# A change to a kernel

A Trainium2 kernel in raw Bass. Each change is traced through the code before it is run; then its result is given, and at the end why.

## The inputs

The reference program's inputs, by name, type and shape:

~~~text
L0_attn_x: float32 [8, 512, 256]
L0_attn_qw: float32 [256, 256]
L0_attn_qb: float32 [256]
L0_attn_kw: float32 [256, 256]
L0_attn_vw: float32 [256, 256]
L0_attn_vb: float32 [256]
L0_attn_ow: float32 [256, 256]
L0_attn_ob: float32 [256]
L0_attn_lna_w: float32 [256]
L0_attn_lnb_w: float32 [256]
L0_attn_lnc_w: float32 [16]
L0_attn_lnd_w: float32 [16]
L0_attn_lqw: float32 [16, 16]
L0_attn_lqb: float32 [16]
L0_attn_lkw: float32 [16, 16]
L0_attn_lkb: float32 [16]
L0_attn_lvw: float32 [16, 16]
L0_attn_lvb: float32 [16]
L0_ffn_router_weight: float32 [32, 256]
L0_ffn_router_bias: float32 [32]
L0_ffn_gate_w: float32 [32, 128, 256]
L0_ffn_up_w: float32 [32, 128, 256]
L0_ffn_down_w: float32 [32, 256, 128]
L0_ffn_shared_gate_w: float32 [256, 256]
L0_ffn_shared_up_w: float32 [256, 256]
L0_ffn_shared_down_w: float32 [256, 256]
~~~

## The kernel

This version passes the check below. Parts that the changes do not touch are left out, as marked.

~~~python
import itertools
from contextlib import ExitStack
import numpy as np
import concourse.bass as bass
from concourse import mybir
F32 = mybir.dt.float32
BF16 = mybir.dt.bfloat16
I32 = mybir.dt.int32
U16 = mybir.dt.uint16
U32 = mybir.dt.uint32
ALU = mybir.AluOpType
ACT = mybir.ActivationFunctionType
AX = mybir.AxisListType
P = 128
BATCH, CTX, D = 8, 512, 256
HEADS, HD = 16, 16
ROWS = 16
TOKENS = BATCH * CTX
TT = TOKENS // P
REST = (CTX - ROWS) // ROWS
E, I, TOPK = 32, 128, 4
GROUPS, GSIZE, TOPG = 4, 8, 2
PAIRS = TOKENS * TOPK
KC = D // P
# ... lines 25 to 29 left out
CAP = TOKENS + P
SPARE = E * CAP
CAP_TILES = CAP // P
USED_MOST = (PAIRS + E * (P - 1)) // P
GROUPS_OF_TILES = [(1, 5), (5, 9), (9, 17), (17, 25), (25, 32)]
PARTS = [(1, 9), (9, 17), (17, 32)]
# ... lines 36 to 42 stand in the diff
PART = 11
LATER = [(a, a + PART) for a in range(FIXED, USED_MOST, PART)]
assert LATER[-1][1] == USED_MOST
# ... lines 46 to 54 stand in the diff
SHARED = TT // 2
UNITS = []
for _q in range(SHARED // 2):
    _a, _b = 2 * _q, 2 * _q + 1
    _last = [("down", _a - 2), ("down", _a - 1)] if _q else []
    if _q < SHARED // 2 - 1:
        UNITS += [("gate", _a), *_last, ("up", _a), ("gate", _b), ("up", _b)]
# ... lines 62 to 91 stand in the diff
FIRST_ROWS = D + E
ROW_AT = {}
for _name, _n in ROW_PARTS:
# ... lines 95 to 103 left out
def build_program(nc, x, qkvo, gate_up, down, sh_gate_up, sh_down, router, rows, cols, local, out,
                  tokens_dram, pairs_dram):
    ctx = ExitStack()
    with ctx:
        def sb(name, shape, dt=F32):
            return ctx.enter_context(nc.sbuf_tensor(name, shape, dt))
        def sem(name):
            return ctx.enter_context(nc.semaphore(name))
        two_banks = [ctx.enter_context(nc.psum_tensor(f"two_banks{i}", [P, 2, 512], F32)) for i in range(4)]
        bank = [two_banks[i // 2][:, i % 2, :] for i in range(8)]
        gu_w = sb("gu_w", [P, E, KC, 2 * I])
# ... lines 115 to 118 left out
        slots_dram = nc.dram_tensor("slots_dram", (SPARE + P, ROW), F32).ap()
        gu_flat = gu_w[:, :].rearrange("p e c i -> p (e c i)")
# ... lines 121 to 125 left out
        def by_expert(first, k):
            at = first + sum(spans[:k])
            return routed[:, at:at + spans[k]].rearrange("p (e t) -> p e t", e=E)
# ... lines 129 to 135 stand in the diff
        ident = sb("ident", [P, P])
# ... lines 137 to 143 left out
        wts = sb("wts", [P, TT, TOPK])
        slot_i = sb("slot_i", [P, TT * TOPK], I32)
# ... lines 146 to 152 stand in the diff
        def row(name):
# ... lines 154 to 157 left out
        work = routing[:, 4 * TT * E:].rearrange("p (m n) -> p m n", m=3)
        def piece(k, n=1):
# ... lines 160 to 164 left out
        def att(k, n=1):
            return scratch[:, 2 * TT * E + TT * E // 2 + k * D:2 * TT * E + TT * E // 2 + (k + n) * D]
        work_flat = work[:, :, :].rearrange("p m n -> p (m n)")
        def att_w(k, n=1):
# ... lines 169 to 176 stand in the diff
        iota_g = sb("iota_g", [P, GROUPS])
        iota_u = sb("iota_u", [P, 2])
        ecol = sb("ecol", [P, 8])
        loopb = sb("loopb", [P, 26 * D])
        def lb(k, n=1):
            return loopb[:, k * D:(k + n) * D]
        xg = lb(0, 17)[:, 0:RING * (D + 4)].rearrange("p (r d) -> p r d", d=D + 4)
        more = work[:, 1:3, :].rearrange("p a n -> p (a n)")
        yb = [more[:, k * D:(k + 1) * D] for k in range(OUTS)]
        silu = att(0).rearrange("p (r n) -> p r n", r=2)
        hid = att(1).rearrange("p (r n) -> p r n", r=2)
        hidT = att(2).rearrange("p (r n) -> p r n", r=2)
# ... lines 189 to 195 stand in the diff
        att_mem_b = dn_w[:, 16:18, :].rearrange("p e d -> p (e d)")
# ... lines 197 to 203 left out
        ones_f = lb(23, 3)[:, 4 * P:5 * P]
        at_a, at_b, at_c = att(0), att(1), att(2)
        at_d = sb("at_d", [P, D])[:, :]
        inT = att(3, 2).rearrange("p (m c t) -> p m c t", m=2, c=KC)
        at_T = att(5).rearrange("p (c t) -> p c t", c=KC)
        prob = att_w(0, 2)
        probT = att_w(2, 2).rearrange("p (j t) -> p j t", j=4)
        att_out = att_w(8, 3).rearrange("p (i n) -> p i n", i=3)
        q_cur = att_w(11).rearrange("p (c t) -> p c t", c=KC)
# ... lines 213 to 224 left out
        gu_in = [sem(f"gu_in{h}") for h in range(2)]
        dn_in = [sem(f"dn_in{h}") for h in range(2)]
        shared_w_in = sem("shared_w_in")
        blank_made = sem("blank_made")
        blanked = sem("blanked")
# ... lines 230 to 234 left out
        xn_turned = sem("xn_turned")
# ... lines 236 to 246 left out
        blanks_known = sem("blanks_known")
        spare_made = sem("spare_made")
        slots_ready = sem("slots_ready")
        staged = sem("staged")
        moved = [sem(f"moved{r}") for r in range(RING)]
        ecol_ready = sem("ecol_ready")
        table_turned = sem("table_turned")
        tables_ready = sem("tables_ready")
# ... lines 255 to 266 left out
        up_done = sem("up_done")
# ... lines 268 to 271 left out
        pair_added = sem("pair_added")
# ... lines 273 to 280 left out
        early_turn_ps = [bank[0][:, 0:D].rearrange("p (c t) -> p c t", c=KC),
                         bank[7][:, 0:D].rearrange("p (c t) -> p c t", c=KC)]
# ... lines 283 to 289 stand in the diff
        logit_0_ps = bank[7][:, D:D + E]
# ... lines 291 to 298 left out
        def _(sp):
            sp.dma_start(x_sb[:, 0, :], x[:, 0:ROWS, :]).then_inc(att_x_in, 16)
            sp.dma_start(row_sb[:, 0:FIRST_ROWS], rows[:, 0:FIRST_ROWS].to_broadcast([P, FIRST_ROWS])).then_inc(ob_in, 16)
            for g, (a, b) in enumerate(GROUPS_OF_TILES):
                sp.dma_start(x_sb[:, a:b, :].rearrange("p j d -> p (j d)"),
                             x_rest[:, :, (a - 1) * D:(b - 1) * D]).then_inc(x_in[g], 16)
                if g == 0:
                    sp.dma_start(rt_w[:, :, :], router).then_inc(router_in, 16)
            sp.dma_start(row_sb[:, FIRST_ROWS:], rows[:, FIRST_ROWS:].to_broadcast([P, ROW_LEN - FIRST_ROWS])
                         ).then_inc(small_in, 16)
            sp.dma_start(sgu_w[:, :, :, :], sh_gate_up).then_inc(shared_w_in, 16)
            sp.dma_start(sdn_w[:, :, :], sh_down).then_inc(shared_w_in, 16)
# ... lines 311 to 356 stand in the diff
                rows_at.clear()
# ... lines 358 to 361 left out
            sp.wait_ge(parts_scattered, 1)
            def store(a, b):
                if a == 0:
                    sp.dma_start(out[:, 0:ROWS, :], x_sb[:, 0, :]).then_inc(stored, 16)
# ... lines 366 to 368 left out
            for n in range(TT):
                if n >= LOADS:
                    sp.wait_ge(tile_summed, n - LOADS + 1)
# ... lines 372 to 382 left out
        def _(pool):
            made = [0]
            def const(ins):
                made[0] += 1
                ins.then_inc(consts_made, 1)
                pool.wait_ge(consts_made, made[0])
            const(pool.memset(half[:, :], -0.5))
            const(pool.memset(ident[:, :], 0.0))
            const(pool.affine_select(ident[:, :], ident[:, :], [[-1, P]], ALU.not_equal, 1.0, base=0,
                                     channel_multiplier=1))
# ... lines 393 to 400 left out
            for mask, n, width in ((head_mask, HEADS // 2, HD), (quad_mask, 4, 32)):
                const(pool.memset(mask[:, :], 1.0))
                const(pool.affine_select(mask[:, :], mask[:, :], [[-width, n]], ALU.is_ge, 0.0, base=0,
# ... lines 404 to 412 stand in the diff
                q = batch_mask[32 * g:32 * g + 32]
                const(pool.affine_select(q[:, 0, :], q[:, 0, :], [[0, ROWS]], ALU.is_ge, MASKED, base=ROWS - 1,
                                         channel_multiplier=-1))
                const(pool.affine_select(q[:, 1, :], q[:, 1, :], [[0, ROWS]], ALU.is_ge, MASKED, base=-ROWS,
                                         channel_multiplier=1))
# ... lines 418 to 424 left out
            const(pool.iota(pair_ids[:, :], [[1, TT * TOPK]], base=0, channel_multiplier=TT * TOPK))
            const(pool.affine_select(lower[:, :], ones_b[:, :], [[1, P]], ALU.is_gt, 0.0, base=0,
# ... lines 427 to 432 stand in the diff
            assert made[0] == N_CONSTS
            for what in ROOTS[3:]:
                inverse_root(what)
# ... lines 436 to 442 stand in the diff
                pool.wait_ge(staged, 2 * n + 2)
                for k in range(TOPK):
                    r = n % MOVES * TOPK + k
                    at = t * TOPK + k
                    pool.indirect_dma_start(out=slots_dram,
                                            out_offset=bass.IndirectOffsetOnAxis(ap=slot_i[:, at:at + 1], axis=0),
                                            in_=xg[:, r, 0:ROW], in_offset=None).then_inc(moved[r], 16)
                    pool.memset(pause[:, n * TOPK + k:n * TOPK + k + 1], 0.0)
            def scatter(u):
                pool.wait_ge(y_ready, u + 1)
                pool.indirect_dma_start(out=pairs_dram,
                                        out_offset=bass.IndirectOffsetOnAxis(
                                            ap=xg[:, u % RING, D:ROW].bitcast(I32), axis=0),
                                        in_=yb[u % OUTS], in_offset=None, bounds_check=PAIRS - 1,
# ... lines 457 to 463 stand in the diff
                    scatter(u)
# ... lines 465 to 469 left out
        def _(act):
            act.dma_start(col_sb[:, :], cols).then_inc(attw_in, 16)
            act.dma_start(local_sb[:, :, :], local).then_inc(attw_in, 16)
            def normalise(n, t):
                if n >= 4:
                    act.wait_ge(xn_turned, n - 3)
# ... lines 476 to 498 left out
            def units(a, b):
                for unit, j in UNITS[a:b]:
                    if unit == "gate":
                        act.wait_ge(gate_done, j + 1)
                        wait_if(act, pair_hid_ready, j)
                        act.activation(pair_silu, gate_ps, ACT.Silu).then_inc(pair_silu_done, 1)
                    elif unit == "down":
                        act.wait_ge(pair_y_done, j + 1)
                        act.activation(pair_kept_in[j], pair_y_ps.rearrange("p i d -> p (i d)"), ACT.Copy
                                       ).then_inc(pair_kept, 1)
# ... lines 509 to 527 left out
            for step in range(ATT_STEPS):
# ... lines 529 to 544 left out
                if step + 1 in LOGIT_STEPS:
                    act.wait_ge(att_pe, step + 1)
                    act.activation(at_T[:, :, :].rearrange("p c t -> p (c t)"), att_ps[1][:, 0:D], ACT.Copy
                                   ).then_inc(att_ready, 1)
                if step - 1 in LOGIT_STEPS:
                    act.wait_ge(att_pe, step + 1)
# ... lines 551 to 556 left out
            units(BEFORE_TURN, BEFORE_LOGITS)
            load_table(ACT.Sigmoid)
# ... lines 559 to 572 stand in the diff
            def gate(u):
                act.wait_ge(gu_done, u + 1)
                wait_if(act, hid_ready, u - 1)
                act.activation(silu[:, u % 2, 0:I], bank[2 + u % 2][:, 0:I], ACT.Silu).then_inc(silu_done, 1)
# ... lines 577 to 584 stand in the diff
                keep_x(a + 1)
# ... lines 586 to 590 left out
                        keep_y(u - 2)
# ... lines 592 to 598 stand in the diff
        def _(pe):
            pe.wait_ge(consts_made, 3)
            def turn(n):
# ... lines 602 to 607 left out
                ins.then_inc(xn_turned, 1)
            def logits(n, o):
                pe.wait_ge(xnT_ready, n + 1)
                for c in range(KC):
                    ins = pe.matmul(o, xnT[:, n, c, :], rt_w[:, c, :], start=(c == 0), stop=(c == KC - 1),
                                    skip_group_check=True)
                ins.then_inc(logits_done, 1)
            def logits_of_tile(n):
                part, at = [(k, n + 1 - a) for k, (a, b) in enumerate(PARTS) if a <= n + 1 < b][0]
                logits(n, logit_ps[part][:, at * E:(at + 1) * E])
            def rank(part):
                pe.wait_ge(hot_ready, part + 1)
                if part < len(PARTS):
                    a, b = PARTS[part]
                    pe.matmul(rank_ps[part], ones_b[:, :], prefix[part][:, :, 0:b - a].rearrange("p e t -> p t e"), start=True,
# ... lines 623 to 631 stand in the diff
                ins.then_inc(rank_done, 1)
            for n in range(TT - 1):
# ... lines 634 to 638 left out
                if n == RANK_EARLY:
                    pe.wait_ge(consts_made, N_CONSTS)
# ... lines 641 to 647 left out
            def units(a, b):
                for unit, j in UNITS[a:b]:
                    if unit == "gate":
                        if j == 0:
                            pe.wait_ge(shared_w_in, 32)
                        wait_if(pe, pair_silu_done, j)
                        if j == SHARED - 2:
                            pe.wait_ge(xnT_ready, TT)
                        gate_or_up(j, sgu_w[:, :, :, 0:I], gate_ps).then_inc(gate_done, 1)
                    elif unit == "up":
                        wait_if(pe, pair_hid_ready, j)
                        gate_or_up(j, sgu_w[:, :, :, I:2 * I], up_ps).then_inc(up_done, 1)
                    else:
                        q, h = divmod(j, 2)
                        pe.wait_ge(pair_hid_ready, 2 * q + 2)
                        if j == 0:
                            pe.wait_ge(scores_done, len(PARTS))
                        wait_if(pe, pair_kept, j)
                        for i in range(2):
                            for m in range(2):
                                t = (2 * h + i) * P
# ... lines 669 to 674 stand in the diff
                step[0] += 1
# ... lines 676 to 681 stand in the diff
            for m, src in enumerate((at_a, at_b)):
# ... lines 683 to 757 left out
            logits(TT - 1, logit_0_ps)
# ... lines 759 to 769 stand in the diff
                for c in range(KC):
                    ins = pe.transpose(turn_ps[u % 2][:, c, :], xg[:, u % RING, c * P:(c + 1) * P], ident[:, :])
                ins.then_inc(x_turned, 1)
            def gate_up_of(u, eid):
# ... lines 774 to 780 stand in the diff
                wait_if(pe, hid_ready, u - 1)
# ... lines 782 to 785 left out
            def turn_hid(u):
                pe.wait_ge(hid_ready, u + 1)
                wait_if(pe, hidT_ready, u - 1)
                pe.transpose(bank[4 + u % 2][:, 0:P], hid[:, u % 2, 0:I], ident[:, :]).then_inc(hid_turned, 1)
            def down_of(u, eid):
                pe.wait_ge(hidT_ready, u + 1)
                if u == 0:
                    pe.wait_ge(dn_in[0], 16)
                    pe.wait_ge(dn_in[1], 16)
                    pe.wait_ge(pair_kept, SHARED)
# ... lines 796 to 800 left out
            def part(a, end):
                ids = {}
                def load_ids(u):
# ... lines 804 to 810 stand in the diff
                load_ids(a)
                turn_x(a)
                load_ids(a + 1)
# ... lines 814 to 823 stand in the diff
                turn_hid(end - 1)
# ... lines 825 to 830 left out
        def _(dve):
            done = [0]
            def seq(ins):
                done[0] += 1
                ins.then_inc(dve_seq, 1)
                dve.wait_ge(dve_seq, done[0])
# ... lines 837 to 873 left out
            def chosen(a, b, nth, work):
# ... lines 875 to 919 left out
                masked = work[:, 0, 0:n * E].rearrange("p (t e) -> p t e", e=E)
# ... lines 921 to 926 stand in the diff
                    k = nth - 1
# ... lines 928 to 934 left out
            def slots_of(a, b, nth, counts, start, chosen_of):
                n = b - a
                placed_ab = placed3[:, a:b]
                dve.wait_ge(rank_done, nth)
# ... lines 939 to 944 left out
                seq(ins)
# ... lines 946 to 951 stand in the diff
                                                                                   hot[k][:, :, 1:].rearrange("p e t -> p t e")))
                      for k in range(len(PARTS))]
            pieces.append(itertools.chain(chosen(0, 1, len(PARTS) + 1, work),
                                          slots_of(0, 1, len(PARTS) + 1, rank_ps[-1], next_slot,
# ... lines 956 to 964 stand in the diff
            def units(a, b):
                for unit, j in UNITS[a:b]:
                    if unit == "up":
                        q, m = divmod(j, 2)
                        dve.wait_ge(pair_silu_done, j + 1)
                        dve.wait_ge(up_done, j + 1)
                        wait_if(dve, pair_y_done, 2 * q)
                        dve.tensor_tensor(pair_hid[:, m, :], pair_silu, up_ps, ALU.mult).then_inc(pair_hid_ready, 1)
            def add_pairs(where, at):
                for j in ADD_AT.get((where, at), []):
                    dve.wait_ge(pair_kept, j + 1)
                    dve.wait_ge(staged, 2 * (2 * j + 2))
                    if j < SHARED - 1:
                        x_of = x_sb[:, 2 * j + 1:2 * j + 3, :].rearrange("p t d -> p (t d)")
                        dve.tensor_tensor(x_of, x_of, pair_kept_in[j], ALU.add).then_inc(pair_added, 1)
                    else:
                        dve.tensor_tensor(x_sb[:, TT - 1, :], x_sb[:, TT - 1, :], pair_kept_in[j][:, 0:D], ALU.add)
                        seq(dve.tensor_tensor(x_sb[:, 0, :], x_sb[:, 0, :], pair_kept_in[j][:, D:], ALU.add))
                        dve.sem_inc(pair_added, 1)
            def from_pe():
                pes[0] += 1
                for step in range(ahead[0], pes[0]):
                    units(*UNITS_FROM[step:step + 2])
# ... lines 988 to 995 stand in the diff
                pes[0] += 1
# ... lines 997 to 1014 left out
            dve.wait_ge(consts_made, N_CONSTS)
            seq(dve.memset(hot[0][:, :, 0], 0.0))
            next_of(0)
            shifts(*GROUPS_OF_TILES[3])
            for _ in range(4):
                next_of(0)
            add_bias(4)
            for _ in range(2):
                next_of(0)
# ... lines 1024 to 1027 left out
            dve.scalar_tensor_tensor(shift[:, a:b], mv[:, a:b, 0:1].rearrange("p t a -> p (t a)"), -1.0,
                                     rstd[:, a:b], ALU.mult, ALU.mult).then_inc(norm_ready, 1)
# ... lines 1030 to 1138 left out
            seq(dve.tensor_scalar(var_e[:, 0:1], mv[:, 0, 1:2], EPS, None, ALU.add))
            newton(rstd[:, 0:1], var_e[:, 0:1], hst[:, 6, 0:1])
            dve.scalar_tensor_tensor(shift[:, 0:1], mv[:, 0, 0:1], -1.0, rstd[:, 0:1], ALU.mult, ALU.mult
                                     ).then_inc(norm_ready, 1)
            units(UNITS_FROM[-1], BEFORE_LOGITS)
            unit = BEFORE_LOGITS
            for _ in range(4):
                next_of(3)
# ... lines 1147 to 1178 stand in the diff
                h, part = divmod(part, 3 * TOPK + 2)
                a, b = HALVES[h]
                k, op = divmod(part, 3)
                if k < TOPK and op == 0:
                    seq(dve.tensor_tensor(tmp3[:, a:b], placed3[:, a:b], top8[:, a:b, k:k + 1].to_broadcast([P, b - a, E]),
                                          ALU.is_equal))
                elif k < TOPK and op == 1:
                    seq(dve.tensor_tensor(tmp3[:, a:b], tmp3[:, a:b], sc3[:, a:b], ALU.mult))
                elif k < TOPK:
                    seq(dve.tensor_reduce(wts[:, a:b, k:k + 1], tmp3[:, a:b], AX.X, ALU.add))
                elif op == 0:
                    seq(dve.tensor_reduce(sum4[:, a:b], wts[:, a:b, :], AX.X, ALU.add))
                    seq(dve.tensor_scalar(sum4[:, a:b], sum4[:, a:b], 1e-20, None, ALU.add))
                else:
                    seq(dve.reciprocal(sum4[:, a:b], sum4[:, a:b]))
                    seq(dve.tensor_scalar(sum4[:, a:b], sum4[:, a:b], ROUTE_SCALE, None, ALU.mult))
                    seq(dve.tensor_tensor(wts[:, a:b, :], wts[:, a:b, :],
                                          sum4[:, a:b].unsqueeze(2).to_broadcast([P, b - a, TOPK]), ALU.mult))
# ... lines 1197 to 1201 left out
            def keep_hid(u):
                dve.wait_ge(hid_turned, u + 1)
                wait_if(dve, y_done, u - 1)
# ... lines 1205 to 1215 stand in the diff
            used_parts(dve, slots, part)
            for n in range(0, TT, 2):
                for k in range(TOPK):
                    for i, m in enumerate((n, n + 1)):
                        if k == 0:
                            dve.wait_ge(pairs_in[m % LOADS], 16 * (m // LOADS + 1))
                        else:
                            dve.wait_ge(added, n * (TOPK - 1) + 2 * (k - 1) + i + 1)
# ... lines 1224 to 1229 left out
def kernel(**inputs):
# ... lines 1231 to 1236 left out
    gate_up = np.concatenate([a["gate_w"], a["up_w"]], axis=1).transpose(0, 2, 1)
# ... lines 1238 to 1262 left out
~~~

## The check

Each version is built for the chip and then run in the instruction-level simulator with its race detector on. The run must end, and the outputs must be finite and agree with the reference within bounds. A version can fail by a data race, a semaphore race, a deadlock, NaN or inf, wrong values, a read of memory that it has not written, or a refusal by the build. The simulator fills memory that was never written with NaN and refuses most reads of bytes that still belong to an earlier tile.

## Change 1, to the kernel above

~~~diff
--- before.py
+++ after.py
@@ -36,7 +36,7 @@
 HALVES = [(0, 16), (16, 32)]
 OUT_GROUPS = [(0, 1), (1, 9), (9, 17), (17, 25), (25, 28), (28, 30), (30, 32)]
 LOADS = 8
-N_CONSTS = 30
+N_CONSTS = 31
 MAGIC = float(0x5f3759df)
 HUGE = 3e38
 FIXED = 137
@@ -46,9 +46,11 @@
 MOVES = 4
 RING = MOVES * TOPK
 ROW = D + 1
-BLANK_ROWS = 2 * P
+EARLY = 32
+assert EARLY <= (PARTS[1][1] - 1) * TOPK - E * (P - 1) // P
 OUTS = 8
 EIDS = 4
+TABLE = 160
 ATT_STEPS = 4 + 6 * ITERATIONS - 1 + 2
 LOGIT_STEPS = [4 + 6 * it + 2 for it in range(ITERATIONS)]
 ROOTS = [1, GROUPS_OF_TILES[0], 1, *GROUPS_OF_TILES[1:4]]
@@ -62,30 +64,34 @@
     else:
         UNITS += [*_last, ("gate", _a), ("up", _a), ("gate", _b), ("up", _b), ("down", _a), ("down", _b)]
 UNITS_AT = [2, 2, 2, 2]
-UNITS_AT += [2, 2, 2, 3, 1, 1]
-UNITS_AT += [2, 1, 2, 2, 1, 1]
-UNITS_AT += [1, 1, 2, 2, 1, 2, 1]
+UNITS_AT += [2, 2, 2, 3, 2, 2]
+UNITS_AT += [1, 2, 2, 2, 1, 1]
+UNITS_AT += [1, 1, 2, 2, 0, 1, 1]
 assert len(UNITS_AT) == ATT_STEPS
 UNITS_FROM = [sum(UNITS_AT[:_i]) for _i in range(ATT_STEPS + 1)]
 UNITS_AT_OF = [max(i for i in range(ATT_STEPS) if UNITS_FROM[i] <= UNITS.index(("down", j))) for j in range(SHARED)]
 BEFORE_TURN = UNITS_FROM[-1] + 2
 BEFORE_LOGITS = BEFORE_TURN + 2
 assert BEFORE_LOGITS == UNITS.index(("gate", SHARED - 2))
-ROUTE_AT = {0: [(1, 0), (1, 1)], 1: [(1, 2), (1, 3)], 2: [(1, 4)], 3: [(1, 5), (1, 6)],
-            4: [(2, 0)], 5: [(2, 1)], 6: [(2, 2)], 7: [(2, 3)], 8: [(2, 4)], 9: [(2, 5), (2, 6)]}
-RANK_AT = {step + 1: part for step, pieces in ROUTE_AT.items() for part, piece in pieces if piece == 4}
+ROUTE_AT = {0: [(1, 0), (1, 1)], 1: [(1, 2), (1, 3)], 2: [(1, 4), (1, 5)], 3: [(1, 6), (1, 7)],
+            4: [(2, 0)], 5: [(2, 1)], 6: [(2, 2)], 7: [(2, 3)], 8: [(2, 4)], 9: [(2, 5)], 10: [(2, 6)], 11: [(2, 7)]}
+RANK_AT = {step + 1: part for step, pieces in ROUTE_AT.items() for part, piece in pieces if piece == 5}
+TABLE_AT = 12
+TABLE_STEP = 5
 EARLY_STAGE = {14: 0, 18: 1, 22: 2, 26: 3}
 RANK_EARLY = 18
-SCATTER_US, FIRST_US, ATT_US, STEP_US = 5.2, 47.0, 62.0, 5.5
+SCATTER_US, FIRST_US, LANDING_US = 5.1, 46.5, 5.0
+STEP_US = [60, 64, 73, 81, 88, 95, 99, 104, 110, 117, 122, 126, 129, 133, 139, 143, 146, 149, 154, 161, 165, 169, 172]
+assert len(STEP_US) == ATT_STEPS
+def att_step(us, least=0):
+    steps = [i for i in range(least, ATT_STEPS) if STEP_US[i] >= us]
+    return ("att", steps[0]) if steps else ("tail", 0)
 STAGE_AT = {}
 for _n in range(MOVES, TT - 1):
-    _us = FIRST_US + SCATTER_US * _n - 9.6
-    _at = max(int((_us - ATT_US) / STEP_US), 0)
-    STAGE_AT.setdefault(("att", _at) if _at < ATT_STEPS else ("tail", 0), []).append(_n)
+    STAGE_AT.setdefault(att_step(FIRST_US + SCATTER_US * (_n - MOVES + 1) + LANDING_US), []).append(_n)
 ADD_AT = {}
 for _j in range(SHARED):
-    _at = max(int((FIRST_US + SCATTER_US * (2 * _j + 1) - 7.0 - ATT_US) / STEP_US), 2 + UNITS_AT_OF[_j])
-    ADD_AT.setdefault(("att", _at) if _at < ATT_STEPS else ("tail", 0), []).append(_j)
+    ADD_AT.setdefault(att_step(FIRST_US + SCATTER_US * (2 * _j + 2 - MOVES) + LANDING_US + 3.0, 2 + UNITS_AT_OF[_j]), []).append(_j)
 KEPT_IN_XNT = 12
 ROW_PARTS = [("ob", D), ("bias", E), ("lna", D), ("lnb", D), ("lqb", HD), ("lkb", HD), ("lvb", HD), ("lnc", HD),
              ("lnd", HD)]
@@ -129,7 +135,7 @@
         hot = [by_expert(0, k) for k in range(len(PARTS))]
         prefix = [by_expert(sum(spans), k) for k in range(len(PARTS))]
         resets = [by_expert(2 * sum(spans), 0), by_expert(2 * sum(spans), 0), by_expert(2 * sum(spans) - spans[1], 2)]
-        blank = gu_flat[:, 24 * D:24 * D + 2 * ROW].rearrange("p (j d) -> p j d", d=ROW)
+        blank = sb("blank", [P, ROW])
         row_sb = sb("row_sb", [P, ROW_LEN])
         col_sb = sb("col_sb", [P, 4])
         rt_w = sb("rt_w", [P, KC, E])
@@ -146,7 +152,8 @@
         pause = sb("pause", [P, TT * TOPK], BF16)
         pair_ids = sb("pair_ids", [P, TT * TOPK], I32)
         used = sb("used", [1, 4], I32)
-        tables = sb("tables", [1, 4 * P], I32)
+        tables = sb("tables", [1, 2, TABLE], I32)
+        chunk = sb("chunk", [P, 3, E + 1])
         blank_at = sb("blank_at", [1, E], I32)
         first_slot = sb("first_slot", [P, E])
         next_slot = sb("next_slot", [P, E])
@@ -169,8 +176,8 @@
             return work_flat[:, k * D:(k + n) * D]
         load4 = gu_w[:, 0:2 * LOADS].rearrange("p (s e) c i -> p s (e c i)", s=LOADS
                                                ).rearrange("p s (k d) -> p s k d", k=TOPK)
-        small = sb("small", [P, 7, TT * GROUPS])
-        e_row = sb("e_row", [P, 8, E])
+        small = sb("small", [P, 7, TT * GROUPS // 2])
+        e_row = sb("e_row", [P, 9, E])
         top8 = sb("top8", [P, TT, 8])
         lower = sb("lower", [P, P], BF16)
         ones_b = sb("ones_b", [P, P], BF16)
@@ -189,7 +196,7 @@
         xT = att(3, 2).rearrange("p (r c t) -> p r c t", r=2, c=KC)
         pair_silu = lb(17, 2)
         pair_kept_in = [xnT[:, 2 * j:2 * j + 2].rearrange("p n c t -> p (n c t)") for j in range(KEPT_IN_XNT)] + [
-            att_w(5, 2), att_w(9, 2), att(3, 2), lb(23, 2)]
+            att_w(0, 2), att_w(2, 2), lb(23, 2), lb(17, 2)]
         pair_hid = lb(19, 4).rearrange("p (m t) -> p m t", m=2)
         table_out = sb("table_out", [P, 16])
         att_mem = dn_w[:, 0:16, :].rearrange("p e d -> p (e d)")
@@ -283,7 +290,8 @@
         logit_ps = [bank[4], bank[5], bank[6]]
         rank_ps = [bank[1][:, 0:8 * E], bank[1][:, 8 * E:16 * E], bank[1][:, 0:15 * E], bank[1][:, 0:E]]
         total_ps = bank[1][:, 15 * E:16 * E]
-        table_ps = bank[5][0:1, 0:4 * P]
+        early_total_ps = bank[1][:, 0:E]
+        table_ps = bank[1][0:1, :].rearrange("p (k n) -> p k n", k=4)
         att_ps = [bank[4], bank[5], bank[7], bank[0]]
         gate_ps, up_ps = bank[2], bank[3]
         pair_y_ps = bank[6].rearrange("p (i d) -> p i d", i=2)
@@ -311,46 +319,56 @@
             sp.dma_start(w4[:, :, :, :], qkvo).then_inc(w4_in, 16)
             sp.dma_start(dn_w[:, 18:E], down[:, 18:E]).then_inc(dn_in[1], 16)
             sp.wait_ge(blank_made, 2)
-            sp.dma_start(slots_dram[SPARE:SPARE + P, :], blank[:, 0, :]).then_inc(spare_made, 16)
-            sp.wait_ge(blanks_known, 1)
-            for first in range(0, E, 4):
-                _, starts = nc.values_load_multi_w_load_instructions(
-                    blank_at[0:1, first:first + 4], engines=(mybir.EngineType.SP,), min_val=0, max_val=SPARE - BLANK_ROWS,
-                    skip_runtime_bounds_check_because="a slot of an expert that is followed by P or more rows of its own")
-                for at in starts:
-                    sp.dma_start(slots_dram[bass.ds(at, BLANK_ROWS), :].rearrange("(p j) d -> p (j d)", j=2),
-                                 blank[:, :, :].rearrange("p j d -> p (j d)")).then_inc(blanked, 16)
-            sp.wait_ge(blanked, 16 * E)
-            sp.wait_ge(spare_made, 16)
-            sp.wait_ge(xn_turned, TT - 1)
+            sp.dma_start(slots_dram[SPARE:SPARE + P, :], blank[:, :]).then_inc(spare_made, 16)
+            sp.wait_ge(slots_ready, len(PARTS))
             for m in range(2):
                 e = slice(8 * m, 8 * m + 8)
                 sp.dma_start(gu_w[:, e], gate_up[:, e]).then_inc(gu_in[0], 16)
+            sp.wait_ge(pair_added, KEPT_IN_XNT)
+            sp.wait_ge(up_done, SHARED - 2)
+            for e in (slice(16, 23), slice(23, E - 2)):
+                sp.dma_start(gu_w[:, e], gate_up[:, e]).then_inc(gu_in[1], 16)
             sp.wait_ge(norm_ready, len(GROUPS_OF_TILES) + 1)
             sp.dma_start(dn_w[:, 0:18], down[:, 0:18]).then_inc(dn_in[0], 16)
             sp.wait_ge(up_done, SHARED)
-            sp.wait_ge(pair_added, KEPT_IN_XNT)
-            for m in range(2, 4):
-                e = slice(8 * m, 8 * m + 8)
-                sp.dma_start(gu_w[:, e], gate_up[:, e]).then_inc(gu_in[1], 16)
+            sp.dma_start(gu_w[:, E - 2:], gate_up[:, E - 2:]).then_inc(gu_in[1], 16)
+            sp.wait_ge(spare_made, 16)
+            blanks_at = {}
+            def make_blank(e):
+                if e == 0:
+                    sp.wait_ge(blanks_known, 1)
+                first = e // EIDS * EIDS
+                if first not in blanks_at:
+                    _, blanks_at[first] = nc.values_load_multi_w_load_instructions(
+                        blank_at[0:1, first:first + EIDS], engines=(mybir.EngineType.SP,), min_val=0, max_val=SPARE - P,
+                        skip_runtime_bounds_check_because="a slot of an expert that is followed by P or more rows of its own")
+                sp.dma_start(slots_dram[bass.ds(blanks_at[first][e % EIDS], P), :], blank[:, :]).then_inc(blanked, 16)
             rows_at = {}
             def load_row(u):
                 first = u // EIDS * EIDS
                 if first not in rows_at:
                     _, rows_at[first] = nc.values_load_multi_w_load_instructions(
-                        tables[0:1, 2 * P + first:2 * P + first + EIDS], engines=(mybir.EngineType.SP,), min_val=0,
+                        tables[0:1, 1, first:first + EIDS], engines=(mybir.EngineType.SP,), min_val=0,
                         max_val=SPARE, skip_runtime_bounds_check_because="clamped to the spare rows where the table is made")
                 return rows_at[first][u % EIDS]
             def load_tile(u):
-                if u >= RING:
+                if u < RING:
+                    sp.wait_ge(moved[u], 16 * len(range(u, TT * TOPK, RING)))
+                else:
                     sp.wait_ge(x_turned, u - RING + 1)
                     sp.wait_ge(scattered[(u - RING) % OUTS], 16 * ((u - RING) // OUTS + 1))
                 sp.dma_start(xg[:, u % RING, 0:ROW], slots_dram[bass.ds(load_row(u), P), :]).then_inc(xg_in[u % RING], 16)
             sp.wait_ge(tables_ready, 1)
-            for r in range(RING):
-                sp.wait_ge(moved[r], 16 * len(range(r, TT * TOPK, RING)))
+            for n in range((PARTS[1][1] - 1) * TOPK - RING, (PARTS[1][1] - 1) * TOPK):
+                sp.wait_ge(moved[n % RING], 16 * (n // RING + 1))
             for u in range(FIXED):
+                if u == EARLY:
+                    sp.wait_ge(blanked, 16 * E)
+                    sp.wait_ge(tables_ready, 2)
                 load_tile(u)
+                if EARLY // 2 <= u < EARLY:
+                    for e in range(2 * u - EARLY, 2 * u - EARLY + 2):
+                        make_blank(e)
             for k in range(OUTS):
                 sp.wait_ge(scattered[k], 16 * len(range(k, FIXED, OUTS)))
             def part(a, b):
@@ -404,9 +422,8 @@
                                          channel_multiplier=1))
                 const(pool.affine_select(mask[:, :], mask[:, :], [[width, n]], ALU.is_ge, 0.0, base=width - 1,
                                          channel_multiplier=-1))
-            pool.memset(blank[:, :, 0:D], 0.0).then_inc(blank_made, 1)
-            pool.iota(blank[:, :, D:ROW].rearrange("p j a -> p (j a)").bitcast(I32), [[0, 2]], base=PAIRS,
-                      channel_multiplier=0).then_inc(blank_made, 1)
+            pool.memset(blank[:, 0:D], 0.0).then_inc(blank_made, 1)
+            pool.iota(blank[:, D:ROW].bitcast(I32), [[0, 1]], base=PAIRS, channel_multiplier=0).then_inc(blank_made, 1)
             inverse_root(ROOTS[0])
             const(pool.memset(batch_mask[:, :, :], 0.0))
             for g in range(4):
@@ -427,6 +444,7 @@
                                      channel_multiplier=-1))
             inverse_root(ROOTS[2])
             const(pool.memset(e_row[:, :, :], 0.0))
+            const(pool.memset(chunk[:, :, :], 0.0))
             for k in (0, 2):
                 const(pool.memset(resets[k], 1.0))
                 const(pool.memset(resets[k][:, :, 0:1], 0.0))
@@ -436,7 +454,6 @@
             for n in range(TT):
                 t = (n + 1) % TT
                 if t == 0:
-                    pool.wait_ge(blanked, 16 * E)
                     pool.wait_ge(slots_ready, len(PARTS) + 1)
                 else:
                     pool.wait_ge(slots_ready, 1 + [a <= t < b for a, b in PARTS].index(True))
@@ -457,7 +474,7 @@
                                         oob_is_err=False).then_inc(scattered[u % OUTS], 16)
             for u in range(FIXED):
                 scatter(u)
-            pool.wait_ge(tables_ready, 1)
+            pool.wait_ge(tables_ready, 2)
             slots = pool.value_load(used[0:1, 0:1], min_val=0, max_val=USED_MOST)
             def part(a, b):
                 for u in range(a, b):
@@ -559,14 +576,13 @@
             act.wait_ge(logits_done, TT)
             scores(0, 1, logit_0_ps)
             load_table(ACT.Silu)
-            units(BEFORE_LOGITS, len(UNITS))
             for n in STAGE_AT.get(("tail", 0), []):
                 stage(n)
+            units(BEFORE_LOGITS, BEFORE_LOGITS + 4)
             stage(TT - 1)
+            units(BEFORE_LOGITS + 4, len(UNITS))
             def keep_x(u):
                 act.wait_ge(x_turned, u + 1)
-                if u == 0:
-                    act.wait_ge(pair_added, SHARED - 1)
                 if u >= 2:
                     act.wait_ge(gu_done, u - 1)
                 act.activation(xT[:, u % 2], turn_ps[u % 2], ACT.Copy).then_inc(xT_ready, 1)
@@ -577,8 +593,6 @@
             def keep_y(u):
                 act.wait_ge(y_done, u + 1)
                 wait_if(act, scattered[u % OUTS], 16 * (u // OUTS))
-                if u == 0:
-                    act.wait_ge(pair_added, SHARED - 2)
                 act.activation(yb[u % OUTS], y_ps(u), ACT.Copy).then_inc(y_ready, 1)
             def part(a, b):
                 keep_x(a)
@@ -592,7 +606,7 @@
                 for u in range(b - 2, b):
                     keep_y(u)
             part(0, FIXED)
-            act.wait_ge(tables_ready, 1)
+            act.wait_ge(tables_ready, 2)
             slots = act.value_load(used[0:1, 0:1], min_val=0, max_val=USED_MOST)
             used_parts(act, slots, part)
         @block.tensor
@@ -623,9 +637,9 @@
                               stop=False, skip_group_check=True)
                     ins = pe.matmul(rank_ps[part], lower[:, :], hot[part][:, :, 1:].rearrange("p e t -> p t e"), start=False,
                                     stop=True, skip_group_check=True)
-                    if part == len(PARTS) - 1:
-                        ins = pe.matmul(total_ps, ones_b[:, :], prefix[part][:, :, b - a], start=True, stop=True,
-                                        skip_group_check=True)
+                    if part:
+                        ins = pe.matmul(early_total_ps if part == 1 else total_ps, ones_b[:, :], prefix[part][:, :, b - a],
+                                        start=True, stop=True, skip_group_check=True)
                 else:
                     pe.matmul(rank_ps[part], lower[:, :], hot_0[:, :], start=True, stop=True, skip_group_check=True)
                     ins = pe.matmul(total_ps, ones_b[:, :], hot_0[:, :], start=True, stop=True, skip_group_check=True)
@@ -669,6 +683,11 @@
                                 ins = pe.matmul(pair_y_ps[:, i, :], pair_hid[:, m, t:t + P], sdn_w[:, m, :], start=(m == 0),
                                                 stop=(m == 1))
                         ins.then_inc(pair_y_done, 1)
+            def turn_table(nth):
+                pe.wait_ge(ecol_ready, nth)
+                for c in range(2 * nth):
+                    ins = pe.matmul(table_ps[:, c, :], ecol[:, c:c + 1], ident[:, :], start=True, stop=True)
+                ins.then_inc(table_turned, 1)
             step = [0]
             def after_dve():
                 units(*UNITS_FROM[step[0]:step[0] + 2])
@@ -676,6 +695,8 @@
                 pe.wait_ge(att_ready, step[0])
                 if step[0] in RANK_AT:
                     rank(RANK_AT[step[0]])
+                if step[0] == TABLE_AT + 1:
+                    turn_table(1)
             after_dve()
             pe.wait_ge(attw_in, 32)
             pe.wait_ge(scores_done, len(PARTS))
@@ -759,11 +780,8 @@
             units(BEFORE_LOGITS, BEFORE_LOGITS + 4)
             rank(len(PARTS))
             units(BEFORE_LOGITS + 4, len(UNITS))
-            pe.wait_ge(ecol_ready, 1)
-            for c in range(4):
-                ins = pe.matmul(table_ps[:, c * P:(c + 1) * P], ecol[:, c:c + 1], ident[:, :], start=True, stop=True)
-            ins.then_inc(table_turned, 1)
             pe.wait_ge(tables_ready, 1)
+            pe.wait_ge(blanks_known, 1)
             def turn_x(u):
                 pe.wait_ge(xg_in[u % RING], 16 * (u // RING + 1))
                 wait_if(pe, xT_ready, u - 1)
@@ -774,7 +792,7 @@
                 pe.wait_ge(xT_ready, u + 1)
                 if u == 0:
                     pe.wait_ge(gu_in[0], 32)
-                    pe.wait_ge(gu_in[1], 32)
+                    pe.wait_ge(gu_in[1], 48)
                     pe.wait_ge(pair_silu_done, SHARED)
                 elif u == 1:
                     pe.wait_ge(pair_hid_ready, SHARED)
@@ -804,7 +822,7 @@
                     first = u // EIDS * EIDS
                     if first not in ids:
                         _, ids[first] = nc.values_load_multi_w_load_instructions(
-                            tables[0:1, first:first + EIDS], engines=(mybir.EngineType.PE,), min_val=0, max_val=E - 1,
+                            tables[0:1, 0, first:first + EIDS], engines=(mybir.EngineType.PE,), min_val=0, max_val=E - 1,
                             skip_runtime_bounds_check_because="clamped to E - 1 where the table is made")
                 def eid(u):
                     return ids[u // EIDS * EIDS][u % EIDS]
@@ -814,10 +832,14 @@
                 turn_x(a + 1)
                 for u in range(a, end):
                     gate_up_of(u, eid(u))
+                    if u == TABLE_STEP:
+                        turn_table(2)
                     if u > a:
                         turn_hid(u - 1)
                     if u > a + 1:
                         down_of(u - 2, eid(u - 2))
+                    if u == TABLE_STEP:
+                        pe.wait_ge(tables_ready, 2)
                     if u + 2 < end:
                         load_ids(u + 2)
                         turn_x(u + 2)
@@ -921,6 +943,7 @@
                 for t in range(a, b):
                     ins = dve.match_replace(masked[:, t - a, :], top8[:, t, :], sel3[:, t - a, :], -HUGE)
                 seq(ins)
+                yield
                 if a == 0:
                     dve.tensor_scalar(hot_0[:, :], masked[:, 0, :], -HUGE, None, ALU.is_equal).then_inc(hot_ready, 1)
                 else:
@@ -946,6 +969,7 @@
                 dve.tensor_scalar(slot_i[:, a * TOPK:b * TOPK].rearrange("p (t k) -> p t k", k=TOPK), top8[:, a:b, 0:TOPK],
                                   -1.0, None, ALU.add).then_inc(slots_ready, 1)
                 yield
+            passed2 = e_row[:, 5:9, :].rearrange("p k e -> p (k e)")
             placed = sel
             placed3 = placed.rearrange("p (t e) -> p t e", e=E)
             pieces = [itertools.chain(chosen(*PARTS[k], k + 1, early_work), slots_of(*PARTS[k], k + 1, rank_ps[k], first_slot,
@@ -956,9 +980,63 @@
                                                    hot_0[:, :].unsqueeze(1))))
             def next_of(part):
                 next(pieces[part])
-            def know_blanks():
+            def know_next():
                 seq(dve.tensor_tensor(next_slot[:, :], total_ps, first_slot[:, :], ALU.add))
-                dve.tensor_scalar(blank_at[0:1, :], next_slot[0:1, :], -1.0, None, ALU.add).then_inc(blanks_known, 1)
+            total, number, counts, ends, step = (e_row[:, k, :] for k in range(5))
+            number = number.bitcast(I32)
+            before, taken = chunk[:, 0, :], chunk[:, 1, :]
+            def passed_by(columns):
+                n = len(columns)
+                passed, steps = (e_row[:, 5, :], e_row[:, 6, :]) if n == 1 else (passed2[:, 0:E * n], passed2[:, E * n:2 * E * n])
+                passed = passed.rearrange("p (c e) -> p c e", e=E)
+                steps = steps.rearrange("p (c e) -> p c e", e=E)
+                for c in columns:
+                    ins = dve.tensor_tensor(passed[:, c, :], ends, iota_u[:, c:c + 1].to_broadcast([P, E]), ALU.is_le)
+                seq(ins)
+                seq(dve.tensor_tensor(steps, passed, step.unsqueeze(1).to_broadcast([P, n, E]), ALU.mult))
+                dve.tensor_reduce(ecol[:, 4:4 + n], passed, AX.X, ALU.add)
+                seq(dve.tensor_reduce(ecol[:, 6:6 + n], steps, AX.X, ALU.add))
+                seq(dve.tensor_scalar(ecol[:, 0:n], ecol[:, 4:4 + n], float(E - 1), None, ALU.min))
+            def early_counts():
+                seq(dve.tensor_copy(number, early_total_ps))
+                seq(dve.tensor_scalar(number, number, 7, None, ALU.logical_shift_right))
+                seq(dve.tensor_copy(counts, number))
+            def early_table():
+                seq(dve.tensor_tensor_scan(ends, chunk[:, 2, 0:E], counts, 0.0, ALU.add, ALU.add))
+                seq(dve.tensor_scalar(step, counts, -1.0, float(CAP_TILES), ALU.mult, ALU.add))
+                seq(dve.tensor_scalar(before[:, 1:], ends, float(EARLY), None, ALU.min))
+                seq(dve.tensor_tensor(taken[:, 0:E], before[:, 1:], before[:, 0:E], ALU.subtract))
+                passed_by([0])
+                seq(dve.tensor_tensor(ecol[:, 1:2], ecol[:, 6:7], iota_u[:, 0:1], ALU.add))
+                dve.tensor_scalar(ecol[:, 1:2], ecol[:, 1:2], float(SPARE // P), None, ALU.min).then_inc(ecol_ready, 1)
+            def keep_early_table():
+                dve.wait_ge(table_turned, 1)
+                dve.tensor_copy(tables[0:1, 0, 0:EARLY], table_ps[:, 0, 0:EARLY])
+                dve.tensor_scalar(tables[0:1, 1, 0:EARLY], table_ps[:, 1, 0:EARLY], float(P), None, ALU.mult
+                                  ).then_inc(tables_ready, 1)
+            def late_table():
+                seq(dve.tensor_tensor(total, total_ps, next_slot[:, :], ALU.add))
+                dve.tensor_scalar(blank_at[0:1, :], total[0:1, :], -1.0, None, ALU.add).then_inc(blanks_known, 1)
+                seq(dve.scalar_tensor_tensor(number, total, float(P - 1), first_slot[:, :], ALU.add, ALU.subtract))
+                seq(dve.tensor_scalar(number, number, 7, None, ALU.logical_shift_right))
+                seq(dve.tensor_copy(counts, number))
+                seq(dve.tensor_tensor_scan(ends, chunk[:, 2, 0:E], counts, 0.0, ALU.add, ALU.add))
+                seq(dve.tensor_copy(used[0:1, 0:1], ends[0:1, E - 1:E]))
+                seq(dve.scalar_tensor_tensor(step, counts, -1.0, taken[:, 1:], ALU.mult, ALU.add))
+                seq(dve.tensor_scalar(step, step, float(CAP_TILES), None, ALU.add))
+                seq(dve.scalar_tensor_tensor(ends, ends, float(EARLY), before[:, 1:], ALU.add, ALU.subtract))
+                passed_by([0, 1])
+                seq(dve.scalar_tensor_tensor(ecol[:, 2:4], ecol[:, 6:8], taken[:, 0:1], iota_u[:, :], ALU.add, ALU.add))
+                dve.tensor_scalar(ecol[:, 2:4], ecol[:, 2:4], -float(EARLY), float(SPARE // P), ALU.add, ALU.min
+                                  ).then_inc(ecol_ready, 1)
+            def keep_late_table():
+                dve.wait_ge(table_turned, 2)
+                late = TABLE - P
+                dve.tensor_copy(tables[0:1, 0, EARLY:P], table_ps[:, 0, EARLY:])
+                dve.tensor_copy(tables[0:1, 0, P:], table_ps[:, 1, 0:late])
+                dve.tensor_scalar(tables[0:1, 1, EARLY:P], table_ps[:, 2, EARLY:], float(P), None, ALU.mult)
+                dve.tensor_scalar(tables[0:1, 1, P:], table_ps[:, 3, 0:late], float(P), None, ALU.mult
+                                  ).then_inc(tables_ready, 1)
             pes, exps, ahead = [0], [0], [0]
             def to_pe(ins):
                 ins.then_inc(att_ready, 1)
@@ -988,8 +1066,14 @@
                     add_pairs("att", step)
                     for part, piece in ROUTE_AT.get(step, []):
                         next_of(part)
-                        if (part, piece) == (2, 5):
-                            know_blanks()
+                        if (part, piece) == (1, 6):
+                            early_counts()
+                        elif (part, piece) == (2, 6):
+                            know_next()
+                    if step == TABLE_AT:
+                        early_table()
+                    elif step == TABLE_AT + 1:
+                        keep_early_table()
                 ahead[0] = pes[0]
                 dve.wait_ge(att_pe, pes[0])
             def by_scalar():
@@ -1147,32 +1231,11 @@
                 units(unit, unit + 1)
                 unit += 1
             next_of(3)
+            next_of(3)
             units(unit, len(UNITS))
             next_of(3)
             next_of(3)
-            rest, number, counts, ends = (e_row[:, k, :] for k in range(4))
-            number = number.bitcast(I32)
-            passed, counted = e_row[:, 4:6, :], e_row[:, 6:8, :]
-            seq(dve.tensor_tensor(rest, total_ps, next_slot[:, :], ALU.add))
-            seq(dve.scalar_tensor_tensor(number, rest, float(P - 1), first_slot[:, :], ALU.add, ALU.subtract))
-            seq(dve.tensor_scalar(number, number, 7, None, ALU.logical_shift_right))
-            seq(dve.tensor_copy(counts, number))
-            seq(dve.memset(rest, 0.0))
-            seq(dve.tensor_tensor_scan(ends, rest, counts, 0.0, ALU.add, ALU.add))
-            dve.tensor_copy(used[0:1, 0:1], ends[0:1, E - 1:E])
-            for c in range(2):
-                ins = dve.tensor_tensor(passed[:, c, :], ends, iota_u[:, c:c + 1].to_broadcast([P, E]), ALU.is_le)
-            seq(ins)
-            seq(dve.tensor_tensor(counted, passed, counts.unsqueeze(1).to_broadcast([P, 2, E]), ALU.mult))
-            dve.tensor_reduce(ecol[:, 4:6], passed, AX.X, ALU.add)
-            seq(dve.tensor_reduce(ecol[:, 6:8], counted, AX.X, ALU.add))
-            dve.tensor_scalar(ecol[:, 0:2], ecol[:, 4:6], float(E - 1), None, ALU.min)
-            seq(dve.scalar_tensor_tensor(ecol[:, 2:4], ecol[:, 4:6], float(CAP_TILES), ecol[:, 6:8], ALU.mult, ALU.subtract))
-            seq(dve.tensor_tensor(ecol[:, 2:4], ecol[:, 2:4], iota_u[:, :], ALU.add))
-            dve.tensor_scalar(ecol[:, 2:4], ecol[:, 2:4], float(SPARE // P), None, ALU.min).then_inc(ecol_ready, 1)
-            dve.wait_ge(table_turned, 1)
-            dve.tensor_copy(tables[0:1, 0:2 * P], table_ps[:, 0:2 * P])
-            dve.tensor_scalar(tables[0:1, 2 * P:], table_ps[:, 2 * P:], float(P), None, ALU.mult).then_inc(tables_ready, 1)
+            late_table()
             add_pairs("tail", 0)
             sum4 = small[:, 6, 0:TT]
             def weights(part):
@@ -1205,11 +1268,13 @@
                 dve.tensor_copy(hidT[:, u % 2, 0:P], bank[4 + u % 2][:, 0:P]).then_inc(hidT_ready, 1)
             def part(a, end):
                 for u in range(a, end):
+                    if u == TABLE_STEP:
+                        keep_late_table()
                     hidden(u)
                     if u > a:
                         keep_hid(u - 1)
-                    if 4 <= u < 4 + 2 * (3 * TOPK + 2):
-                        weights(u - 4)
+                    if 8 <= u < 8 + 2 * (3 * TOPK + 2):
+                        weights(u - 8)
                 keep_hid(end - 1)
             part(0, FIXED)
             slots = dve.value_load(used[0:1, 0:1], min_val=0, max_val=USED_MOST)
~~~

### Trace

1. The hunks in order.
- Constants: N_CONSTS 31, `EARLY = 32`, `TABLE = 160`, new UNITS_AT, ROUTE_AT, RANK_AT, STAGE_AT and ADD_AT.
- Buffers: `blank` gets its own tensor, `tables` becomes [1, 2, 160], `chunk` is new, `small` is halved and `e_row` grows to 9 rows.
- `pair_kept_in[12..15]` moves to `att_w(0, 2)`, `att_w(2, 2)`, `lb(23, 2)`, `lb(17, 2)`.
- PSUM: `early_total_ps` and `table_ps` in bank 1.
- SP: new gu_w load order and waits, blanks made late, two-stage tables, early tile loads.
- Pool: `blank` [P, ROW], the `chunk` memset, the `blanked` wait dropped, `tables_ready` 2.
- ACT: tail order changed; the `pair_added` waits in `keep_x` and `keep_y` dropped.
- PE: an extra total matmul and `turn_table` twice.
- DVE: an extra yield, early and late tables, weights from u = 8.

2. Constants. One `const(...)` is added for `chunk`, so 30 becomes 31. UNITS_AT sums to 8 + 13 + 9 + 8 = 38 over 23 entries. BEFORE_TURN is 40 and BEFORE_LOGITS is 42. The index of ("gate", 14) is 4 + 6·6 + 2 = 42, so the assert holds. EARLY: (17 − 1)·4 − 32·127 // 128 = 64 − 31 = 33, and 32 ≤ 33 holds.

3. Pieces. The added yield in `chosen` turns seven pieces into eight and moves the `hot_ready` piece from 4 to 5. RANK_AT uses piece 5, giving {3: 1, 10: 2}. `early_counts` follows (1, 6), the piece that waits for `rank_done`. The tail gains one `next_of(3)`. The counts agree.

4. Is bank 1 safe? `early_total_ps` takes columns 0:32, where `rank_ps[0]` lay; `rank_ps[1]` is 256:512. Each group is finished before the next `start=True`. The Trainium skill's PSUM page says such a start clears bits and not data, so finished results remain. `rank(2)` writes 0:480 at step 10, long after `early_counts` at step 3. `turn_table(1)` runs at step 13, after `know_next` at step 10 and (2, 7) at step 11. `keep_early_table` reads before `rank(3)` is reached. The y banks in the main loop are left out, so nothing is concluded about them.

5. Can SP load early tiles before their rows land? SP waits `moved[n % RING]` ≥ 16·(n // RING + 1) for n = 48..63, which is 64 on every slot and covers 16 tiles. Early tiles hold only full 128-row chunks of those tiles' counts. For u < 16 the load also waits for moved[u] = 128, protecting xg slot u. By u = 16 every slot has reached 128, so `make_blank` for u = 16..31, two experts each, follows all staged writes. At u = 32 SP waits for blanked = 512 and tables_ready = 2. The row order closes.

6. Does the early loop deadlock? PE needs tables_ready 1 and blanks_known, both issued by DVE before its loop. At u = 5 PE does gate_up_of(5), then `turn_table(2)`, whose ecol_ready 2 comes from `late_table`. DVE at u = 5 waits table_turned 2 before `hidden(5)`; PE needs only tables_ready 2 to go on. Loads up to u = 11 do not need the last move, n = 31, which is tile 0. There is no cycle.

7. gu_w loads. If xnT lies over experts 16..31, pair j sits at expert 16 + j; the declaration is left out. Loads 16..29 wait for up_done 14 and pair_added 12, and 30..31 for up_done 16. PE's gu_in[1] count is 48 for three DMAs. slots_ready 3 follows the logits and so the turns that the removed `xn_turned` wait covered. Count and order agree.

8. `lb(17, 2)` is also `pair_silu`. Does pair 15's result overwrite live data? Down 15 needs pair_hid_ready 16, so every read of `pair_silu` is done. `lb(23, 2)` ends at column 512, where `ones_f` begins. Both are clear.

9. Is `att_w(0, 2)` free for pair 12? `att_w(k, n)` is `work_flat[:, k * D:(k + n) * D]`, so pair 12 occupies work_flat columns 0:512. The attention's `prob` is there too, but ("down", 12) is unit 40, which ACT runs in `units(BEFORE_TURN, BEFORE_LOGITS)` after the attention steps.

10. What else writes columns 0:512 afterwards? The fourth piece is `chosen(0, 1, len(PARTS) + 1, work)`, with `masked = work[:, 0, 0:n * E]`. With a = 0 and b = 1, n is 1, so `masked` is `work[:, 0, 0:32]`, which is work_flat columns 0:32: the first 32 columns of pair 12's buffer. `match_replace(masked[:, t - a, :], ..., -HUGE)` writes it, with −3e38 at the selected places.

11. When is pair 12 read? ADD_AT for j = 12 uses least = 2 + UNITS_AT_OF[12]. UNITS_FROM[22] = 37 ≤ 40, so UNITS_AT_OF is 22 and least is 24, beyond 23 steps. `att_step` returns ("tail", 0). `add_pairs("tail", 0)` stands after `late_table()`, which follows every `next_of(3)`.

12. Could the masked write precede the pair's write, leaving it harmless? ACT issues unit 40, then the Sigmoid table, then `scores(0, 1, logit_0_ps)`. The fourth `chosen` works on those scores, so its write comes after ACT's copy. The order is fixed: ACT copy, DVE masked write, DVE add. That gives no race, but the add uses the overwritten columns. `x_of = x_sb[:, 25:27, :]` gets scores and −3e38 in columns 0:32 of tile 25.

13. Does an older placement show the same overlap? Previously pairs 12 and 13 were at columns 1280:1792 and 2304:2816, away from 0:32, and `keep_y` waited for pair_added against `yb`. The move clears `yb` (work[:, 1:3], provided m = 0 holds 1024 columns) but lands on `masked`.

14. Is the result finite? −3e38 is below fp32's limit in magnitude, and the later expert sums are small, so the output stays finite but far from the reference. Earlier hazards examined closed or rest on left-out lines. The certain fault is the overwritten pair 12, so the forecast is wrong values in tile 25's first 32 columns.

Verdict before the run: it gives wrong values (chance of passing: 10 in 100).

### Result

The version deadlocked.

~~~text
DeadlockException: Deadlock detected!
simulate(): machine quiescent with 40 timeline(s) still parked — deadlock:
  Core 0: DVE waits for ACT, ACT waits for PL, PL waits for DVE.
  The program has branches, so an instruction said to be still to come may never run.
  Core 0: DVE is stuck at I-11410 (EventSemaphore, just before kernel.py:1050): pair_silu_done (Sem193) is 0 and must be >= 1. ACT I-3386 (Activation, kernel
~~~

## Trying a fix

DVE stands at its first pair unit with `pair_silu_done` 0 of 1; ACT waits for PL and PL for DVE. Their lines are cut off. The added `yield` gives each router part eight pieces. The tail gained a `next_of(3)`, but part 0 keeps 1 + 4 + 2 = 7 calls. Its last piece, which increments `slots_ready`, never runs. Pool waits for 1, and ACT likely waits in `stage(4)` for `moved`, before its first Silu. Part 0 needs an eighth call. In `range(4)`, before `add_bias(4)`, it keeps the old order of `hot_ready` and the wait for `rank_done`. The patch also mends the separate fault of trace steps 9 to 12: the fourth `chosen` gets its own scratch, since `masked` overwrites pair 12.

~~~diff
--- before.py
+++ after.py
@@ -155,4 +155,5 @@
         tables = sb("tables", [1, 2, TABLE], I32)
         chunk = sb("chunk", [P, 3, E + 1])
+        late_work = sb("late_work", [P, 3, E])
         blank_at = sb("blank_at", [1, E], I32)
         first_slot = sb("first_slot", [P, E])
@@ -976,5 +977,5 @@
                                                                                    hot[k][:, :, 1:].rearrange("p e t -> p t e")))
                       for k in range(len(PARTS))]
-            pieces.append(itertools.chain(chosen(0, 1, len(PARTS) + 1, work),
+            pieces.append(itertools.chain(chosen(0, 1, len(PARTS) + 1, late_work[:, :, :]),
                                           slots_of(0, 1, len(PARTS) + 1, rank_ps[-1], next_slot,
                                                    hot_0[:, :].unsqueeze(1))))
@@ -1101,5 +1102,5 @@
             next_of(0)
             shifts(*GROUPS_OF_TILES[3])
-            for _ in range(4):
+            for _ in range(5):
                 next_of(0)
             add_bias(4)
~~~

Eight calls reach part 0's `slots_ready`, so Pool can move tiles, ACT can go on and DVE gets its Silu. The new scratch costs 384 bytes a partition, below what the change freed in `small` and `tables`. The left-out lines of `chosen` may index it more widely than one tile of E columns. The late tables, the moved pair buffers and the main loop have not run yet, and a race there could now show, so the odds are moderate. Chance of passing: 60 in 100.

The patched version passed the check.

The run confirms that part 0's eighth call ends the deadlock; the patched version was not run on a chip. This cures the fault and gives up nothing of the change but 384 bytes a partition for `late_work`. No run tested that second hunk alone, so the overlap with pair 12 is not proven by a run. That ACT waits in `stage(4)` was a guess at left-out lines. Calling `range(3)` after `add_bias(4)` would also give eight calls, but it would move part 0's `hot_ready` behind `add_bias(4)`, whose lines are left out, and it was not run.

## Why change 1 failed

The rule comes from the code: a semaphore wait passes only after its increment is issued, and a generator issues what stands before a `yield` only when `next` reaches it. Before the change part 0 had seven stops and seven calls, so its `.then_inc(slots_ready, 1)` was reached. The hang guide of the Trainium skill lists unsatisfiable semaphore waits as a cause of hangs, so a chip would hang too (not run).

The trace in hindsight. Step 3 went wrong: "The tail gains one `next_of(3)`. The counts agree." It counted part 3, and parts 1 and 2 through ROUTE_AT, and assumed part 0 followed. Part 0's calls stand in the printed context, unchanged. Setting them beside Pool's `slots_ready` wait would have shown the missing increment. Step 6 looked for cycles in the main loop, far past the hang.

Step 14, resting on steps 9 to 13, called wrong values certain. The run stopped before that point, so the overlap of `masked` with pair 12's `att_w(0, 2)` was not reached. By the printed lines it is likely a real second fault. The patched version does not have it, since there the fourth `chosen` uses `late_work`; no run kept the overlap with the deadlock mended. Step 14 ranked it first only because the earlier hang was missed.

To carry over. When a generator driven by hand-placed `next` calls gains a `yield`, count the calls for every instance against the new number of stops, including instances whose calls the diff leaves untouched.
